# A change to a kernel

A Trainium2 kernel in raw Bass. Each change is traced through the code before it is run; then its result is given, and at the end why.

## The inputs

From the reference program:

~~~python
kernel_name = 'mk_gnn_preln_d1_gnn_r32_5e6e5a'
_drawn_inputs = setup_inputs
def setup_inputs(seed: int=0):
    np.random.seed(seed)
    _w = jnp.asarray
    def _rec_inputs():
        import jax
        import jax.numpy as jnp
        _gk = jax.random.key(seed)
        x = -0.0003713 + 1 * jax.random.normal(jax.random.fold_in(_gk, 1), (50000, 256), jnp.float32)
        src = jax.random.randint(jax.random.fold_in(_gk, 2), (25000,), 0, 50000, jnp.int32)
        dst = jnp.minimum((50000 * jax.random.uniform(jax.random.fold_in(_gk, 3), (25000,)) ** 2.0).astype(jnp.int32), 49999)
        _o = jnp.argsort(dst, stable=True)
        src = src[_o]
        dst = dst[_o]
        edge_attr_256 = -6.47781e-05 + 0.999943 * jax.random.normal(jax.random.fold_in(_gk, 12), (25000, 256), jnp.float32)
        return (x, src, dst, edge_attr_256)
    x, src, dst, edge_attr_256 = _rec_inputs()
    def _L0_gnn_setup():
        import jax, jax.numpy as jnp
        import numpy as np
        N_NODES = 50000
        N_EDGES = 25000
        DIM2 = 256
        N_TYPES = 256
        N_HEADS = 4
        TEMP = 1.0
        key = jax.random.key(seed)
        ks = jax.random.split(key, 8)
        src_embedding = jax.random.normal(ks[0], (N_NODES, DIM2), jnp.float32)
        edge_embedding = jax.random.normal(ks[1], (N_EDGES, DIM2), jnp.float32)
        src_idx = jax.random.randint(ks[2], (N_EDGES,), 0, N_NODES)
        dst_idx = jax.random.randint(ks[3], (N_EDGES,), 0, N_NODES)
        W_fc = jax.random.normal(ks[4], (N_TYPES, DIM2), jnp.float32) / np.sqrt(DIM2)
        b_fc = jnp.zeros((N_TYPES,), jnp.float32)
        Q = jax.random.normal(ks[5], (N_HEADS, N_TYPES), jnp.float32) / np.sqrt(N_TYPES)
        Wg = jax.random.normal(ks[6], (N_HEADS, N_TYPES), jnp.float32) / np.sqrt(N_TYPES)
        bg = jnp.zeros((N_HEADS,), jnp.float32)
        return {'src_embedding': src_embedding, 'edge_embedding': edge_embedding, 'W_fc': W_fc, 'b_fc': b_fc, 'Q': Q, 'Wg': Wg, 'bg': bg, 'src_idx': src_idx, 'dst_idx': dst_idx}
    _L0_gnn_all = _L0_gnn_setup()
    _L0_gnn_in = {k: v for k, v in _L0_gnn_all.items() if k in ('W_fc', 'b_fc', 'Q', 'Wg', 'bg')}
    del _L0_gnn_all
    return {'x': x, 'src': src, 'dst': dst, 'edge_attr_256': edge_attr_256, 'L0_gnn_W_fc': _L0_gnn_in['W_fc'], 'L0_gnn_b_fc': _L0_gnn_in['b_fc'], 'L0_gnn_Q': _L0_gnn_in['Q'], 'L0_gnn_Wg': _L0_gnn_in['Wg'], 'L0_gnn_bg': _L0_gnn_in['bg']}
def setup_inputs(seed=0):
    import zlib
    import numpy as np
    out = dict(_drawn_inputs(seed))
    spreads = {'L0_gnn_b_fc': (0.0, 0.737), 'L0_gnn_bg': (0.0, 0.8)}
    factors = {'L0_gnn_Q': 6.237, 'L0_gnn_Wg': 8.0}
    for name, (base, spread) in spreads.items():
        noise = np.random.default_rng([zlib.crc32(name.encode()), seed]).standard_normal(out[name].shape)
        drawn = base * np.exp(spread * noise) if base else spread * noise
        out[name] = jnp.asarray(drawn.astype(out[name].dtype))
    for name, factor in factors.items():
        out[name] = (out[name] * factor).astype(out[name].dtype)
    return out
~~~

## The kernel

This version passes the check below. Parts that the changes do not touch are left out, as marked.

~~~python
from contextlib import ExitStack
import concourse.bass as bass
from concourse import mybir
F32 = mybir.dt.float32
I32 = mybir.dt.int32
ALU = mybir.AluOpType
ACT = mybir.ActivationFunctionType
AX = mybir.AxisListType
P = 128
BIG = 1.0e30
LN_EPS = 1e-5
BODY = 16
LEAD = 7
ADD_LAG, TURN_LAG, RELU_LAG, MUL_LAG, OUT_LAG = 1, 2, 3, 4, 6
def gnn_layer(nc, x, src, dst, edge_attr, w_fc, b_fc, q_w, g_w, b_g, out):
    N, D = x.shape
    E = src.shape[0]
    T = w_fc.shape[0]
    H = q_w.shape[0]
    K = 2 * H
    C = 2 * H + 1
    KD, KT = D // P, T // P
    TILES = -(-E // P)
    LAST = E - (TILES - 1) * P
    BLK = -(-TILES // P)
    TP = BLK * P
    NODES = -(-N // P)
# ... lines 28 to 30 left out
    NT = T + K
    RING = 124
    QUADS = -(-TILES // 4)
    STAGE = 8
    SPILL = TILES - RING - STAGE
    BEHIND = 12
    TURNS_IN = (0, 1, 6)
    assert RING % 4 == 0 and SPILL % STAGE == 0 and SPILL <= RING and TILES % 4 == 0
    GROUP = 4
    GROUPS = -(-NODES // GROUP)
    STEPS = TILES + NODES - 1
    AHEAD = 12
    HALF = AHEAD // 2
    TURNS = STEPS // AHEAD
# ... lines 45 to 49 left out
    SLOTS = POS // 4
    assert STEPS % HALF and HALF % 3 == 0 and STEPS + AHEAD < 1024 and GROUPS < 128 and POS <= 16
    assert all((j * 683) >> 13 == j // POS for j in range(NODES))
    FULL = N // (GROUP * P)
    assert GROUPS == FULL + 1 and FULL % 2 == 1
    LAST_WHOLE = (N - FULL * GROUP * P) // P
    XS, YS = 4, 4
# ... lines 57 to 61 left out
    with ExitStack() as ctx:
        def sb(name, shape, dt=F32):
            return ctx.enter_context(nc.sbuf_tensor(name, shape, dt))
        def sem(name):
            return ctx.enter_context(nc.semaphore(name))
        bank = ctx.enter_context(nc.psum_tensor("bank", [P, 8, 512], F32))
        p_keep = sb("p_keep", [P, RING + STAGE, T])
        arena = sb("arena", [P, 10240])
        logits = sb("logits", [P, TP, K])
        w_all = sb("w_all", [P, KD, NT])
        bias = sb("bias", [P, NT])
        ident = sb("ident", [P, P])
        ones = sb("ones", [P, P])
        step_tile = sb("step_tile", [P, STEPS])
        rel = sb("rel", [P, STEPS])
        wgt = sb("wgt", [P, STEPS])
        dst_f = sb("dst_f", [P, BLK, P])
        idx = sb("idx", [P, TP], I32)
        spread = sb("spread", [P, AHEAD, P])
        zero = sb("zero", [P, 1])
        stats = sb("stats", [P, BODY, 6])
        mv = sb("mv", [P, BODY, 2])
        rstd = sb("rstd", [P, BODY])
# ... lines 85 to 90 stand in the diff
        node_i = sb("node_i", [P, BLK], I32)
        path = sb("path", [P, HALVES, WORDS], I32)
        path_of = path[0:1, :, :].rearrange("p t w -> p (t w)")
        few = sb("few", [P, 2 * P], I32)
        needs_of, done_of, free_of = few[0:1, :], few[32:33, :], few[64:65, :]
        o = 0
        xg = arena[:, o:o + BODY * D].rearrange("p (t d) -> p t d", d=D); o += BODY * D
        ea = arena[:, o:o + BODY * D].rearrange("p (t d) -> p t d", d=D); o += BODY * D
# ... lines 99 to 117 stand in the diff
        o = 0
        w_nat = tail[:, o:o + KT * D].rearrange("p (c d) -> p c d", c=KT); o += KT * D
        b_rep = tail[:, o:o + KT * P].rearrange("p (c e) -> p c e", c=KT); o += KT * P
        q_t = tail[:, o:o + KT * K].rearrange("p (c k) -> p c k", c=KT); o += KT * K
        qg = tail[0:K, o:o + T]; o += T
        b_col = tail[:, o:o + KT]; o += KT
        before = tail[:, o:o + BLK * STEPS].rearrange("p (b s) -> p b s", b=BLK); o += BLK * STEPS
# ... lines 125 to 133 left out
        assert o <= 32 * T, o
        src_i = p_keep[:, RING - 34, :].rearrange("p (b e) -> p b e", b=BLK).bitcast(I32)
        dst_i = p_keep[:, RING - 33, :].rearrange("p (b e) -> p b e", b=BLK).bitcast(I32)
        pads_set = sem("pads_set")
        src_in, dst_in, w_in = sem("src_in"), sem("dst_in"), sem("w_in")
# ... lines 139 to 145 stand in the diff
        dve_step, pool_step = sem("dve_step"), sem("pool_step")
        gathered = [sem(f"gathered{k}") for k in range(BODY)]
        ea_in = [sem(f"ea_in{k}") for k in range(4)]
        stats_done, mv_done = sem("stats_done"), sem("mv_done")
        std_done, rstd_done, norm_ready = sem("std_done"), sem("rstd_done"), sem("norm_ready")
# ... lines 151 to 158 stand in the diff
        p_ready, zeroed = sem("p_ready"), sem("zeroed")
        reloaded = [sem("reloaded0"), sem("reloaded1")]
        sig_done, summed = sem("sig_done"), sem("summed")
        x_in = [sem(f"x_in{k}") for k in range(XS)]
        x_pool = [sem(f"x_pool{k}") for k in range(XS)]
        stored = [sem(f"stored{k}") for k in range(YS)]
        def rows_of(t):
            return LAST if t == TILES - 1 else P
        def x_row(t):
            return p_keep[0:rows_of(t), t, :] if t < RING else xg[0:rows_of(t), t % BODY, :]
        bound_by_shape = "the slot is below RING + STAGE and the place below POS by how the table is made"
# ... lines 170 to 176 stand in the diff
                whole = (TILES - 1) * P
                sp.dma_start(tile[:, 0, :], dram[0:P * P].rearrange("(t e) -> t e", e=P)).then_inc(done_, 16)
                sp.dma_start(tile[0:TILES - 1 - P, 1, :],
# ... lines 180 to 185 stand in the diff
            with nc.allow_non_contiguous_dma(reason="one column of biases, once"):
                sp.dma_start(b_col, b_fc.rearrange("(c p) -> p c", p=P)).then_inc(w_in, 16)
            sp.dma_start(bias[:, 0:T], b_fc.rearrange("(a n) -> a n", a=1).broadcast_to([P, T])).then_inc(w_in, 16)
            sp.dma_start(bg_b[:, :], b_g.rearrange("(a n) -> a n", a=1).broadcast_to([P, H])).then_inc(w_in, 16)
            ea_rows = edge_attr[0:(TILES - 1) * P, :].rearrange("(t p) d -> p t d", p=P)
            def load_ea(quad):
                if quad >= 4:
                    sp.wait_ge(added, 4 * quad - BODY + 4)
                to = ea[:, 4 * (quad % 4):4 * (quad % 4) + 4, :]
                if quad < QUADS - 1:
                    sp.dma_start(to, ea_rows[:, 4 * quad:4 * quad + 4, :]).then_inc(ea_in[quad % 4], 16)
                else:
                    sp.dma_start(to[:, 0:3, :], ea_rows[:, 4 * quad:4 * quad + 3, :]).then_inc(ea_in[quad % 4], 16)
                    sp.dma_start(to[0:LAST, 3, :], edge_attr[(TILES - 1) * P:E, :]).then_inc(ea_in[quad % 4], 16)
# ... lines 200 to 224 left out
            sp.wait_ge(reloaded[0], 16)
            sp.sem_inc(p_ready, 4)
            with sp.Fori(1, SPILL // 8) as pair:
                reload(2 * pair, 0)
                sp.wait_ge(reloaded[1], 16 * pair)
                sp.sem_inc(p_ready, 4)
                reload(2 * pair + 1, 1)
                sp.wait_ge(reloaded[0], 16 * pair + 16)
                sp.sem_inc(p_ready, 4)
            sp.wait_ge(reloaded[1], 16 * (SPILL // 8))
            sp.sem_inc(p_ready, 4 + STAGE)
        @block.gpsimd
# ... lines 237 to 242 stand in the diff
                               pattern=[[-1, P]], channel_multiplier=1).then_inc(const_set, 1)
            pool.memset(ones[:, :], 1.0).then_inc(const_set, 1)
            pool.iota(count_i, pattern=[[1, STEPS]], base=0, channel_multiplier=0).then_inc(const_set, 1)
            pool.iota(tile_i[:, :], pattern=[[P, BLK]], base=0, channel_multiplier=1).then_inc(const_set, 1)
            pool.memset(eps[:, :], LN_EPS).then_inc(const_set, 1)
            pool.memset(zero[:, :], 0.0).then_inc(const_set, 1)
            pool.memset(path[0:1, HALVES - 1, :], GROUPS).then_inc(const_set, 1)
            pool.memset(logits[:, TILES - 1:TP, :], 0.0).then_inc(const_set, 1)
# ... lines 251 to 280 left out
            for g in range(FULL - FULL % 4, GROUPS):
                slot = g % 4
# ... lines 283 to 290 left out
                ins = pool.tensor_tensor(yout[:, slot, 0:whole, :], yout[:, slot, 0:whole, :],
                                         xin[:, slot, 0:whole, :], ALU.add)
                if g == FULL:
# ... lines 294 to 296 left out
                    ins = pool.tensor_tensor(yout[0:left, slot, whole, :], yout[0:left, slot, whole, :],
# ... lines 298 to 300 left out
        def _(act):
            def normalize(t):
# ... lines 303 to 306 left out
                nc.scalar.activation(u[0:n, t % 4, :], x_row(t), ACT.Relu, bias=negmr[0:n, m:m + 1],
                                     scale=rstd[0:n, m:m + 1]).then_inc(ln_done, 1)
# ... lines 309 to 316 left out
            def root(t):
                m = t % BODY
                act.wait_ge(mv_done, t + 4)
                nc.scalar.activation(rstd[:, m:m + 4], mv[:, m:m + 4, 1], ACT.Sqrt, bias=eps[:, 0:1]).then_inc(std_done, 1)
            act.wait_ge(const_set, 8)
            for k in range(4 - LEAD, TILES + RELU_LAG):
                if 0 <= k < TILES:
                    normalize(k)
                if 0 <= k - RELU_LAG:
# ... lines 326 to 348 stand in the diff
                              x[FULL * GROUP * P:last_row, :].rearrange("(t p) d -> p t d", p=P)
                              ).then_inc(x_in[slot], 16)
                act.dma_start(xin[0:N % P, slot, LAST_WHOLE, :], x[last_row:N, :]).then_inc(x_in[slot], 16)
            def places(z, n):
                return bank[:, 2 * z:2 * z + 2, :].rearrange("p b (h t) -> p (b h) t", h=2)[:, 0:n, :]
            def sigmoid(g, k, steps):
                act.wait_ge(stepped, steps)
                nc.scalar.activation(yout[:, k % YS, :, :], places(k % SLOTS, GROUP), ACT.Sigmoid).then_inc(sig_done, 1)
            def steps_of(three):
                word = act.value_load(done_of[:, bass.ds(three, 1)], min_val=0, max_val=(1 << 30) - 1)
                return word & 1023, (word >> 10) & 1023, word >> 20
# ... lines 360 to 367 stand in the diff
                if k >= YS:
                    act.wait_ge(stored[k % YS], 16 * (k // YS))
                sigmoid(k, k, steps[k % 3])
                act.wait_ge(sig_done, k + 1)
# ... lines 372 to 401 left out
            slot = FULL % YS
            act.wait_ge(stored[slot], 16 * (FULL // YS))
            act.wait_ge(stepped, STEPS + AHEAD)
            last = places(FULL % SLOTS, LAST_WHOLE + 1)
# ... lines 406 to 416 left out
        def _(pe):
            pe.wait_ge(const_set, 8)
            pe.wait_ge(src_f32, 1)
            for b in range(BLK):
                last = nc.tensor.transpose(bank[:, 6, b * P:(b + 1) * P], src_f[:, b, :], ident[:, :])
            last.then_inc(src_turned, 1)
            pe.wait_ge(w_in, 96)
            for c in range(KD):
                for t in range(KT):
                    last = nc.tensor.transpose(bank[:, 7, c * T + t * P:c * T + (t + 1) * P],
                                               w_nat[:, t, c * P:(c + 1) * P], ident[:, :])
            last.then_inc(w_turned, 1)
            for t in range(KT):
                last = nc.tensor.transpose(bank[:, 5, t * K:(t + 1) * K], qg[:, t * P:(t + 1) * P],
# ... lines 431 to 434 left out
            for c in range(KD + 1):
                for t in range(KT):
                    lhs = b_rep[:, t, :] if c == KD else w_nat[:, t, c * P:(c + 1) * P]
                    last = nc.tensor.matmul(bank[:, 4, c * K:(c + 1) * K], lhs, q_t[:, t, :],
                                            start=(t == 0), stop=(t == KT - 1))
            last.then_inc(wq_done, 1)
            def by_step(rows, sel, b0, done_sem):
                for n, cols in ((0, slice(0, 512)), (1, slice(512, STEPS))):
                    for b in range(BLK):
                        last = nc.tensor.matmul(bank[:, b0 + n, 0:cols.stop - cols.start], rows(b), sel[:, b, cols],
                                                start=(b == 0), stop=(b == BLK - 1))
                last.then_inc(done_sem, 1)
# ... lines 447 to 455 left out
            def turn(t):
# ... lines 457 to 460 left out
                for c in range(KD):
                    last = nc.tensor.transpose(bank[:, TURNS_IN[t % len(TURNS_IN)], c * P:c * P + n],
                                               u[0:n, t % 4, c * P:(c + 1) * P], ident[0:n, 0:n])
                last.then_inc(turned, 1)
            def multiply(t):
# ... lines 466 to 469 left out
                for c in range(KD):
                    last = nc.tensor.matmul(bank[0:n, 2 + t % 4, 0:NT], msg_t[:, t % 4, c, 0:n], w_all[:, c, :],
                                            start=(c == 0), stop=(c == KD - 1))
                last.then_inc(multiplied, 1)
# ... lines 474 to 476 left out
                if 0 <= k - MUL_LAG:
                    multiply(k - MUL_LAG)
            pe.wait_ge(p_out, TILES)
            for k in range(K):
# ... lines 481 to 510 stand in the diff
                _, words = nc.values_load_multi_w_load_instructions(
                    path_of[:, bass.ds(half * WORDS, WORDS)], engines=[mybir.EngineType.PE], min_val=0,
                    max_val=(RING + STAGE) * T, skip_runtime_bounds_check_because=bound_by_shape)
                for k in range(n):
# ... lines 515 to 531 left out
        def _(dve):
            steps = [0]
            def then(ins):
                steps[0] += 1
                ins.then_inc(dve_step, 1)
                dve.wait_ge(dve_step, steps[0])
# ... lines 538 to 552 left out
            v.tensor_copy(q_t, bank[:, 5, 0:KT * K].rearrange("p (c k) -> p c k", c=KT)).then_inc(q_t_ready, 1)
# ... lines 554 to 559 left out
            for b in range(BLK):
                v.tensor_scalar(before[:, b, :], count_f[:, :], step_of[:, b:b + 1], None, ALU.is_gt)
                v.tensor_scalar(ended[:, b, :], count_f[:, GROUP:GROUP * P + GROUP:GROUP], node_of[:, b:b + 1], None,
                                ALU.is_gt)
                ins = v.tensor_scalar(diag[:, b, :], ident[:, :], step_of[:, b:b + 1], None, ALU.mult)
            then(ins)
# ... lines 566 to 572 stand in the diff
            then(v.tensor_copy(step_tile[:, :], flat[:, 0:STEPS]))
            for b in range(BLK):
                ins = v.tensor_scalar(sel_0[:, b, :], step_tile[:, :], tile_f[:, b:b + 1], None, ALU.is_equal)
            then(ins)
            dve.sem_inc(sel_ready, 1)
# ... lines 578 to 624 left out
            def evict(t):
                n = rows_of(t)
                if t < RING:
                    to = p_keep[:, t, :]
                else:
                    slot = RING + (t - RING) % STAGE
                    to = p_keep[:, slot, :]
# ... lines 632 to 644 left out
            def invert(t):
                m, c = t % BODY, t // 4 + 1
                dve.wait_ge(std_done, c)
                v.reciprocal(rstd[:, m:m + 4], rstd[:, m:m + 4]).then_inc(rstd_done, 1)
                dve.wait_ge(rstd_done, c)
                v.scalar_tensor_tensor(negmr[:, m:m + 4], mv[:, m:m + 4, 0], -1.0, rstd[:, m:m + 4],
                                       ALU.mult, ALU.mult).then_inc(norm_ready, 1)
            for k in range(-LEAD, TILES + OUT_LAG):
# ... lines 653 to 655 left out
                    add_edge(k - ADD_LAG)
                if 0 <= k - OUT_LAG:
                    evict(k - OUT_LAG)
                if (k + LEAD) % 4 == 3 and k + LEAD < TILES:
# ... lines 660 to 786 stand in the diff
                for k in range(k0, k0 + n):
                    v.tensor_scalar(spread[:, k, :], bank[:, 7, P:2 * P], rel[:, bass.ds(s0 + k, 1)],
                                    wgt[:, bass.ds(s0 + k, 1)], ALU.is_equal, ALU.mult).then_inc(spread_ready, 1)
            def need(n):
# ... lines 791 to 797 stand in the diff
            s0 = TURNS * AHEAD
            need(2 * TURNS)
            spreads(s0, 0, HALF)
            dve.wait_ge(p_ready, TILES)
# ... lines 802 to 822 left out
~~~

## The check

Each version is built for the chip and then run in the instruction-level simulator with its race detector on. The run must end, and the outputs must be finite and agree with the reference within bounds. A version can fail by a data race, a semaphore race, a deadlock, NaN or inf, wrong values, a read of memory that it has not written, or a refusal by the build. The simulator fills memory that was never written with NaN and refuses most reads of bytes that still belong to an earlier tile.

## Change 1, to the kernel above

~~~diff
--- before.py
+++ after.py
@@ -85,6 +85,8 @@
         negmr = sb("negmr", [P, BODY])
         eps = sb("eps", [P, 1])
         bg_b = sb("bg_b", [P, H])
+        next_i = sb("next_i", [P, BLK, 2], I32)
+        next_f = sb("next_f", [P, BLK, 2])
         tile_f = sb("tile_f", [P, BLK])
         tile_i = sb("tile_i", [P, BLK], I32)
         node_of = sb("node_of", [P, BLK])
@@ -99,19 +101,55 @@
         u = arena[:, o:o + 4 * D].rearrange("p (t d) -> p t d", d=D); o += 4 * D
         msg_t = arena[:, o:o + 4 * D].rearrange("p (t c e) -> p t c e", c=KD, e=P); o += 4 * D
         assert o <= 10240
-        o = 0
         RW = BLK * P
-        val = arena[:, o:o + C * RW].rearrange("p (k e) -> p k e", k=C); o += C * RW
+        o = XS * GROUP * D
         run = arena[:, o:o + C * RW].rearrange("p (k e) -> p k e", k=C); o += C * RW
         tot = arena[:, o:o + C * RW].rearrange("p (k e) -> p k e", k=C); o += C * RW
-        flag = arena[:, o:o + 6 * RW].rearrange("p (k e) -> p k e", k=6); o += 6 * RW
-        row_b = arena[0:C, o:o + 6 * (TP + 1)].rearrange("p (k t) -> p k t", k=6); o += 6 * (TP + 1)
-        carry = arena[:, o:o + BLK * 2 * C].rearrange("p (b s k) -> p b s k", b=BLK, s=2); o += BLK * 2 * C
-        assert o <= 10240
-        row_a = logits[0:C, :, :].rearrange("p t k -> p (t k)")[:, 0:7 * (TP + 1)].rearrange("p (k t) -> p k t", k=7)
-        sel_1 = arena[:, C * RW:C * RW + BLK * STEPS].rearrange("p (b s) -> p b s", b=BLK)
-        assert BLK * STEPS <= C * RW
-        ends = tot[:, 0, 0:BLK * 2 * C].rearrange("p (b s k) -> p b s k", b=BLK, s=2)
+        joins = arena[:, o:o + RW + 1]; o += RW + 1
+        neg = arena[:, o:o + RW + 1]; o += RW + 1
+        in_first = arena[:, o:o + RW]; o += RW
+        in_last = arena[:, o:o + RW]; o += RW
+        end = arena[:, o:o + RW]; o += RW
+        def small(base, o, *dims):
+            n = 1
+            for d in dims:
+                n *= d
+            flat_ = base[:, o:o + n]
+            names = "abcd"[:len(dims)]
+            if len(dims) > 1:
+                flat_ = flat_.rearrange("p (" + " ".join(names) + ") -> p " + " ".join(names),
+                                        **{k: d for k, d in zip(names[1:], dims[1:])})
+            return flat_, o + n
+        cm, o = small(arena, o, BLK, 2)
+        one_node, o = small(arena, o, BLK)
+        wc, o = small(arena, o, BLK, 2)
+        cneg, o = small(arena, o, BLK, 2)
+        wneg, o = small(arena, o, BLK)
+        keep_cols, o = small(arena, o, BLK, 2, C)
+        far_m, o = small(arena, o, BLK, 2, H)
+        m_all, o = small(arena, o, BLK, 2, H)
+        ex, o = small(arena, o, BLK, 2, H)
+        dg, o = small(arena, o, BLK, 2)
+        mn, o = small(arena, o, BLK, 2, H)
+        mx, o = small(arena, o, BLK, 2)
+        assert o <= 10240, o
+        after_rows = logits[:, :, :].rearrange("p t k -> p (t k)")
+        top = after_rows[:, 0:H * RW].rearrange("p (k e) -> p k e", k=H)
+        o = H * RW
+        chain = after_rows[0:C, o:o + 2 * (TP + 1)].rearrange("p (s t) -> p s t", s=2)
+        chain_pads = after_rows[0:C, o:o + 2 * (TP + 1):2 * (TP + 1) - 1]; o += 2 * (TP + 1)
+        own, o = small(after_rows, o, BLK, 2, C)
+        far, o = small(after_rows, o, BLK, 2, C)
+        far_w, o = small(after_rows, o, BLK, 2, C)
+        se, o = small(after_rows, o, BLK, 2)
+        gain, o = small(after_rows, o, BLK, 2, H)
+        assert o <= TP * K, o
+        sel_1 = after_rows[:, 0:BLK * STEPS].rearrange("p (b s) -> p b s", b=BLK)
+        assert BLK * STEPS <= H * RW + 2 * (TP + 1)
+        spare = spread[:, :, :].rearrange("p k n -> p (k n)")
+        w_run = spare[:, 0:H * RW].rearrange("p (k e) -> p k e", k=H)
+        keep_neg = spare[0:C, H * RW:H * RW + 2 * TP].rearrange("p (s t) -> p s t", s=2)
+        keep_row = wgt[0:C, 0:2 * TP].rearrange("p (s t) -> p s t", s=2)
         xin = arena[:, 0:XS * GROUP * D].rearrange("p (s q d) -> p s q d", s=XS, q=GROUP)
         yout = arena[:, XS * GROUP * D:(XS + YS) * GROUP * D].rearrange("p (s q d) -> p s q d", s=YS, q=GROUP)
         tail = p_keep[:, RING - 32:RING, :].rearrange("p t d -> p (t d)")
@@ -139,7 +177,7 @@
         const_set = sem("const_set")
         src_f32, src_turned, idx_ready = sem("src_f32"), sem("src_turned"), sem("idx_ready")
         w_turned, qg_turned, q_t_ready, b_ready = sem("w_turned"), sem("qg_turned"), sem("q_t_ready"), sem("b_ready")
-        wq_done, w_ready = sem("wq_done"), sem("w_ready")
+        wq_done = sem("wq_done")
         before_ready, lo_summed, sel_ready = sem("before_ready"), sem("lo_summed"), sem("sel_ready")
         rel_summed = sem("rel_summed")
         tables_ready = sem("tables_ready")
@@ -151,8 +189,11 @@
         ln_done, added, turned, relu_done = sem("ln_done"), sem("added"), sem("turned"), sem("relu_done")
         multiplied, p_out, padded = sem("multiplied"), sem("p_out"), sem("padded")
         spilled = [sem("spilled0"), sem("spilled1")]
-        rows_turned, ends_turned, carries_ready = sem("rows_turned"), sem("ends_turned"), sem("carries_ready")
-        totals_ready, carries_turned = sem("totals_ready"), sem("carries_turned")
+        next_in = sem("next_in")
+        rows_turned, rows_read = sem("rows_turned"), sem("rows_read")
+        keep_ready, keep_turned, keep_set = sem("keep_ready"), sem("keep_turned"), sem("keep_set")
+        ends_ready, ends_turned = sem("ends_ready"), sem("ends_turned")
+        chain_ready, chain_turned = sem("chain_ready"), sem("chain_turned")
         diff_ready, exp_done = sem("diff_ready"), sem("exp_done")
         c_ready, wgt_summed, wgt_ready = sem("c_ready"), sem("wgt_summed"), sem("wgt_ready")
         spread_ready, stepped = sem("spread_ready"), sem("stepped")
@@ -170,7 +211,7 @@
         block = ctx.enter_context(nc.Block())
         @block.sync
         def _(sp):
-            sp.wait_ge(pads_set, 2)
+            sp.wait_ge(pads_set, 3)
             for half in range(2):
                 sp.sem_inc(spilled[half], 16)
             for dram, tile, done_ in ((src, src_i, src_in), (dst, dst_i, dst_in)):
@@ -180,6 +221,15 @@
                              dram[P * P:whole].rearrange("(t e) -> t e", e=P)).then_inc(done_, 16)
                 sp.dma_start(tile[TILES - 1 - P:TILES - P, 1, 0:LAST],
                              dram[whole:E].rearrange("(t e) -> t e", t=1)).then_inc(done_, 16)
+            with nc.allow_non_contiguous_dma(reason="one node for each tile, twice, once"):
+                ends_of = dst[0:(TILES - 1) * P].rearrange("(t e) -> t e", e=P)
+                sp.dma_start(next_i[1:P, 0, 0:1], ends_of[0:P - 1, P - 1:P]).then_inc(next_in, 16)
+                sp.dma_start(next_i[0:TILES - P, 1, 0:1], ends_of[P - 1:TILES - 1, P - 1:P]).then_inc(next_in, 16)
+                sp.dma_start(next_i[0:P, 0, 1:2], ends_of[1:P + 1, 0:1]).then_inc(next_in, 16)
+                sp.dma_start(next_i[0:TILES - 2 - P, 1, 1:2], ends_of[P + 1:TILES - 1, 0:1]).then_inc(next_in, 16)
+                last_tile = (TILES - 1) * P
+                sp.dma_start(next_i[TILES - 2 - P:TILES - 1 - P, 1, 1:2],
+                             dst[last_tile:last_tile + 1].rearrange("(t e) -> t e", e=1)).then_inc(next_in, 16)
             sp.dma_start(w_nat, w_fc.rearrange("(c p) d -> p c d", p=P)).then_inc(w_in, 16)
             sp.dma_start(qg[0:H, :], q_w).then_inc(w_in, 16)
             sp.dma_start(qg[H:K, :], g_w).then_inc(w_in, 16)
@@ -237,6 +287,7 @@
         def _(pool):
             pool.memset(src_i, 0).then_inc(pads_set, 1)
             pool.memset(dst_i, PAD).then_inc(pads_set, 1)
+            pool.memset(next_i[:, :, :], -1).then_inc(pads_set, 1)
             pool.memset(ident[:, :], 0.0).then_inc(pool_step, 1)
             pool.wait_ge(pool_step, 1)
             pool.affine_select(out=ident[:, :], in_=ident[:, :], compare_op=ALU.not_equal, fill=1.0, base=0,
@@ -326,23 +377,35 @@
                     relu(k - RELU_LAG)
                 if (k + LEAD) % 4 == 0 and k + LEAD - 4 < TILES:
                     root(k + LEAD - 4)
+            x_rows = x[0:FULL * GROUP * P, :].rearrange("(t p) d -> p t d", p=P)
+            def load_x(g, slot):
+                act.dma_start(xin[:, slot, :, :], x_rows[:, bass.ds(g * GROUP, GROUP), :]).then_inc(x_in[slot], 16)
+            act.wait_ge(ln_done, TILES)
+            for g in range(XS):
+                load_x(g, g)
+            act.wait_ge(keep_turned, 1)
+            turned_keep = bank[0:C, 5, :].rearrange("p (s t) -> p s t", s=2)
+            nc.scalar.activation(keep_row, turned_keep, ACT.Copy).then_inc(keep_set, 1)
+            nc.scalar.activation(keep_neg, turned_keep, ACT.Copy, scale=BIG, bias=-BIG).then_inc(keep_set, 1)
             act.wait_ge(diff_ready, 1)
-            nc.scalar.activation(val[:, 0:H, :], val[:, 0:H, :], ACT.Exp).then_inc(exp_done, 1)
+            nc.scalar.activation(w_run, w_run, ACT.Exp).then_inc(exp_done, 1)
             act.wait_ge(diff_ready, 2)
-            nc.scalar.activation(run[:, H:K, :], run[:, H:K, :], ACT.Exp).then_inc(exp_done, 1)
+            nc.scalar.activation(ex, ex, ACT.Exp).then_inc(exp_done, 1)
+            act.wait_ge(diff_ready, 3)
+            nc.scalar.activation(run[:, 0:H, :], run[:, 0:H, :], ACT.Exp).then_inc(exp_done, 1)
+            act.wait_ge(diff_ready, 4)
+            nc.scalar.activation(mn, mn, ACT.Exp).then_inc(exp_done, 1)
             def clear(z):
                 nc.scalar.activation(bank[:, 2 * z:2 * z + 2, :], zero[:, 0:1].unsqueeze(2).broadcast_to([P, 2, 512]),
                                      ACT.Copy).then_inc(zeroed, 1)
             nc.scalar.activation(eps[:, 0:1], zero[:, 0:1], ACT.Sigmoid)
+            act.wait_ge(rows_read, 1)
             for z in range(SLOTS):
                 clear(z)
             act.wait_ge(tables_ready, 1)
             act.wait_ge(wgt_ready, 1)
-            x_rows = x[0:FULL * GROUP * P, :].rearrange("(t p) d -> p t d", p=P)
             o_rows = out[0:FULL * GROUP * P, :].rearrange("(t p) d -> p t d", p=P)
             last_row = (FULL * GROUP + LAST_WHOLE) * P
-            def load_x(g, slot):
-                act.dma_start(xin[:, slot, :, :], x_rows[:, bass.ds(g * GROUP, GROUP), :]).then_inc(x_in[slot], 16)
             def load_last_x():
                 slot = FULL % XS
                 act.dma_start(xin[:, slot, 0:LAST_WHOLE, :],
@@ -360,8 +423,6 @@
             def store(g, slot):
                 act.wait_ge(summed, g + 1)
                 act.dma_start(o_rows[:, bass.ds(g * GROUP, GROUP), :], yout[:, slot, :, :]).then_inc(stored[slot], 16)
-            for g in range(XS):
-                load_x(g, g)
             for k in range(PERIOD):
                 if k % 3 == 0:
                     steps = steps_of(k // 3)
@@ -481,30 +542,41 @@
                 for b in range(BLK):
                     last = nc.tensor.transpose(bank[:, k // 2, (k % 2) * TP + b * P:(k % 2) * TP + (b + 1) * P],
                                                logits[:, b * P:(b + 1) * P, k], ident[:, :])
-            last.then_inc(rows_turned, 1)
-            def turn_ends(cols, m, count):
-                pe.wait_ge(totals_ready, count)
+                if k % H == H - 1:
+                    last.then_inc(rows_turned, 1)
+            def turn_ends(cols, m, b0):
                 for side in range(2):
                     for b in range(BLK):
-                        last = nc.tensor.transpose(bank[0:m, 5, side * TP + b * P:side * TP + (b + 1) * P],
+                        last = nc.tensor.transpose(bank[0:m, b0, side * TP + b * P:side * TP + (b + 1) * P],
                                                    cols(b, side), ident[:, :])
-                last.then_inc(ends_turned, 1)
-            def turn_carries(m, count):
-                pe.wait_ge(carries_ready, count)
+                return last
+            def turn_chain(m, count):
+                pe.wait_ge(chain_ready, count)
                 for b in range(BLK):
                     for side in range(2):
-                        o = (2 * b + side) * C
-                        last = nc.tensor.transpose(bank[:, 4, o:o + m], row_b[0:m, 3 + side, b * P:(b + 1) * P],
+                        o = 2 * P + (2 * b + side) * C
+                        last = nc.tensor.transpose(bank[:, 7, o:o + m], chain[0:m, side, b * P + side:(b + 1) * P + side],
                                                    ident[0:m, 0:m])
-                last.then_inc(carries_turned, 1)
+                last.then_inc(chain_turned, 1)
             edge_of = lambda b, side: b * P + (P - 1) * side
-            turn_ends(lambda b, side: ends[:, b, side, :], C, 1)
-            turn_ends(lambda b, side: tot[:, 0:H, edge_of(b, side)], H, 2)
-            turn_carries(H, 1)
-            turn_ends(lambda b, side: tot[:, 0:C, edge_of(b, side)], C, 3)
-            turn_carries(C, 2)
+            pe.wait_ge(keep_ready, 1)
+            turn_ends(lambda b, side: keep_cols[:, b, side, :], C, 5).then_inc(keep_turned, 1)
+            pe.wait_ge(ends_ready, 1)
+            turn_ends(lambda b, side: top[:, :, edge_of(b, side)], H, 6).then_inc(ends_turned, 1)
+            turn_chain(H, 1)
+            pe.wait_ge(ends_ready, 2)
+            turn_ends(lambda b, side: own[:, b, side, :], C, 6).then_inc(ends_turned, 1)
+            turn_chain(C, 2)
             pe.wait_ge(c_ready, 1)
-            by_step(lambda b: flag[:, 2, b * P:(b + 1) * P], sel_1, 6, wgt_summed)
+            c_of = lambda b: run[:, 8, b * P:(b + 1) * P]
+            for b in range(BLK):
+                last = nc.tensor.matmul(bank[:, 6, 0:P], c_of(b), sel_1[:, b, 0:P], start=(b == 0), stop=(b == BLK - 1))
+            last.then_inc(wgt_summed, 1)
+            for n, cols in ((6, slice(P, 512)), (7, slice(512, STEPS))):
+                for b in range(BLK):
+                    last = nc.tensor.matmul(bank[:, n, cols.start % 512:cols.stop - 512 * (n - 6)], c_of(b),
+                                            sel_1[:, b, cols], start=(b == 0), stop=(b == BLK - 1))
+            last.then_inc(wgt_summed, 1)
             places = bank[:, :, :].rearrange("p b n -> p (b n)")
             p_rows = p_keep[:, :, :].rearrange("p t d -> p (t d)")
             def steps(half, s0, k0, n):
@@ -566,7 +638,10 @@
             dve.sem_inc(before_ready, 1)
             dve.wait_ge(wq_done, 1)
             v.tensor_copy(w_all[:, :, T:NT], bank[:, 4, 0:KD * K].rearrange("p (c k) -> p c k", c=KD))
-            v.tensor_copy(bias[:, T:NT], bank[:, 4, KD * K:(KD + 1) * K]).then_inc(w_ready, 1)
+            then(v.tensor_copy(bias[:, T:NT], bank[:, 4, KD * K:(KD + 1) * K]))
+            then(v.tensor_tensor(bias[:, T + H:NT], bias[:, T + H:NT], bg_b[:, :], ALU.add))
+            dve.wait_ge(next_in, 80)
+            v.tensor_copy(next_f[:, :, :], next_i[:, :, :])
             dve.wait_ge(lo_summed, 1)
             flat = bank[:, :, :].rearrange("p b n -> p (b n)")
             v.tensor_copy(bank[:, 7, P:2 * P], count_f[:, 0:P])
@@ -660,127 +735,139 @@
                     collect(k + LEAD - 3)
                 if (k + LEAD) % 4 == 1 and 0 <= k + LEAD - 5 < TILES:
                     invert(k + LEAD - 5)
-            same, same_next, end, in_first, in_last, neg = (flag[:, n, :] for n in range(6))
-            per_blk = lambda a: a.rearrange("p (b e) -> p b e", b=BLK)
-            dst_rows = dst_f[:, :, :].rearrange("p b e -> p (b e)")
             dve.wait_ge(turned, TILES)
             dve.wait_ge(multiplied, TILES)
-            v.memset(same, 0.0)
-            then(v.memset(same_next, 0.0))
-            v.tensor_tensor(per_blk(same)[:, :, 1:P], dst_f[:, :, 1:P], dst_f[:, :, 0:P - 1], ALU.is_equal)
-            then(v.tensor_tensor(per_blk(same_next)[:, :, 0:P - 1], dst_f[:, :, 1:P], dst_f[:, :, 0:P - 1],
-                                 ALU.is_equal))
+            same, same_next = joins[:, 0:RW], joins[:, 1:RW + 1]
+            neg_same, neg_next = neg[:, 0:RW], neg[:, 1:RW + 1]
+            per_blk = lambda a: a.rearrange("p (b e) -> p b e", b=BLK)
+            row = lambda k: bank[:, k // 2, (k % 2) * RW:(k % 2 + 1) * RW]
+            at_ends = lambda a, k: a.rearrange("p k (b e) -> p b e k", b=BLK)[:, :, 0:P:P - 1, 0:k]
+            for_b = lambda a: a.unsqueeze(2).broadcast_to([P, BLK, 2])
+            for_k = lambda a, k: a.unsqueeze(3).broadcast_to([P, BLK, 2, k])
+            swap = lambda a: a[:, :, ::-1, :]
+            v.memset(joins[:, 0:RW + 1:P], 0.0)
+            then(v.tensor_tensor(per_blk(same)[:, :, 1:P], dst_f[:, :, 1:P], dst_f[:, :, 0:P - 1], ALU.is_equal))
+            v.memset(tot[:, 0, :], 1.0)
+            v.tensor_scalar(neg, joins, 1.0, BIG, ALU.subtract, ALU.mult)
+            v.tensor_tensor(cm, next_f[:, :, :], dst_f[:, :, 0:P:P - 1], ALU.is_equal)
+            then(v.tensor_tensor(one_node, dst_f[:, :, 0], dst_f[:, :, P - 1], ALU.is_equal))
+            then(v.tensor_tensor(wc, cm, for_b(one_node), ALU.mult))
+            v.tensor_copy(keep_cols, for_k(wc, C)).then_inc(keep_ready, 1)
+            dve.wait_ge(rows_turned, 1)
+            for n in range(H):
+                ins = v.tensor_tensor_scan(w_run[:, n, :], neg_same, row(n), 0.0, ALU.add, ALU.max)
+            then(ins)
+            dve.wait_ge(rows_turned, 2)
+            for n in range(H):
+                ins = v.tensor_tensor_scan(top[:, n, ::-1], neg_next[:, ::-1], w_run[:, n, ::-1], -BIG,
+                                           ALU.add, ALU.max)
+            then(ins)
+            dve.sem_inc(ends_ready, 1)
+            v.tensor_tensor(w_run, bank[:, 0:2, :].rearrange("p b (k e) -> p (b k) e", k=2), top, ALU.subtract
+                            ).then_inc(diff_ready, 1)
+            for n in range(H, K):
+                v.tensor_tensor_scan(run[:, n, :], same, row(n), 0.0, ALU.mult, ALU.add)
+            v.tensor_tensor_scan(run[:, K, :], same, tot[:, 0, :], 0.0, ALU.mult, ALU.add).then_inc(rows_read, 1)
+            v.tensor_scalar(cneg, cm, 1.0, BIG, ALU.subtract, ALU.mult)
+            v.tensor_scalar(wneg, one_node, 1.0, BIG, ALU.subtract, ALU.mult)
             v.tensor_scalar(end, same_next, -1.0, 1.0, ALU.mult, ALU.add)
-            v.tensor_scalar(neg, same, 1.0, BIG, ALU.subtract, ALU.mult)
+            def link(k, keeps, pad, ops, count):
+                dve.wait_ge(ends_turned, count)
+                ends = bank[0:k, 6, :].rearrange("p (s t) -> p s t", s=2)
+                v.memset(chain_pads, pad)
+                v.tensor_tensor_scan(chain[0:k, 0, 1:TP + 1], keeps[0:k, 0, :], ends[:, 1, :], pad, *ops)
+                then(v.tensor_tensor_scan(chain[0:k, 1, 0:TP][:, ::-1], keeps[0:k, 1, ::-1], ends[:, 0, ::-1], pad, *ops))
+                dve.sem_inc(chain_ready, 1)
+            from_far = bank[:, 7, 2 * P:2 * P + BLK * 2 * C].rearrange("p (b s k) -> p b s k", b=BLK, s=2)
+            dve.wait_ge(keep_set, 2)
+            link(H, keep_neg, -BIG, (ALU.add, ALU.max), 1)
+            dve.wait_ge(exp_done, 1)
+            for n in range(H):
+                ins = v.tensor_tensor_scan(run[:, n, :], same, w_run[:, n, :], 0.0, ALU.mult, ALU.add)
+            then(ins)
+            then(v.tensor_tensor(run, run, end.unsqueeze(1).broadcast_to([P, C, RW]), ALU.mult))
+            dve.wait_ge(chain_turned, 1)
+            own_top = at_ends(top, H)
+            then(v.tensor_tensor(far_m, from_far[:, :, :, 0:H], for_k(cneg, H), ALU.add))
+            v.tensor_tensor(m_all, own_top, far_m, ALU.max)
+            then(v.tensor_tensor(ex, swap(far_m), for_k(for_b(wneg), H), ALU.add))
+            then(v.tensor_tensor(m_all, m_all, ex, ALU.max))
+            v.tensor_tensor(ex, own_top, m_all, ALU.subtract).then_inc(diff_ready, 1)
+            for n in range(C):
+                ins = v.tensor_tensor_scan(tot[:, n, ::-1], same_next[:, ::-1], run[:, n, ::-1], 0.0,
+                                           ALU.mult, ALU.add)
+            then(ins)
+            dve.wait_ge(exp_done, 2)
+            own_tot = at_ends(tot, C)
+            v.tensor_tensor(own[:, :, :, 0:H], own_tot[:, :, :, 0:H], ex, ALU.mult)
+            then(v.tensor_copy(own[:, :, :, H:C], own_tot[:, :, :, H:C]))
+            dve.sem_inc(ends_ready, 1)
+            over_h = lambda a: a.unsqueeze(1).broadcast_to([P, H, RW])
+            deg = run[:, 8, :]
+            then(v.tensor_scalar(deg, tot[:, K, :], 1.0, None, ALU.max))
+            then(v.reciprocal(deg, deg))
+            then(v.tensor_tensor(run[:, 0:H, :], tot[:, H:K, :], over_h(deg), ALU.mult))
+            link(C, keep_row, 0.0, (ALU.mult, ALU.add), 2)
+            then(v.tensor_tensor(run[:, 4:6, :], run[:, 0:2, :], run[:, 2:4, :], ALU.max))
+            then(v.tensor_tensor(run[:, 4, :], run[:, 4, :], run[:, 5, :], ALU.max))
+            v.tensor_tensor(run[:, 0:H, :], run[:, 0:H, :], over_h(run[:, 4, :]), ALU.subtract).then_inc(diff_ready, 1)
+            dve.wait_ge(chain_turned, 2)
+            flat3 = lambda a: a.rearrange("p b s k -> p (b s) k")
+            flat2 = lambda a: a.rearrange("p b s -> p (b s)")
+            mine = own
+            then(v.tensor_tensor(far, from_far, for_k(cm, C), ALU.mult))
+            v.tensor_tensor(mine, mine, far, ALU.add)
+            then(v.tensor_tensor(far_w, swap(far), for_k(for_b(one_node), C), ALU.mult))
+            then(v.tensor_tensor(mine, mine, far_w, ALU.add))
+            then(v.tensor_scalar(dg, mine[:, :, :, K], 1.0, None, ALU.max))
+            then(v.reciprocal(flat2(dg), flat2(dg)))
+            then(v.tensor_tensor(mn, mine[:, :, :, H:K], for_k(dg, H), ALU.mult))
+            then(v.tensor_reduce(flat2(mx), flat3(mn), AX.X, ALU.max))
+            v.tensor_tensor(mn, mn, for_k(mx, H), ALU.subtract).then_inc(diff_ready, 1)
+            sums, total = tot[:, 0:H, :], run[:, 8, :]
+            pair = lambda a: a.rearrange("p (g k) e -> p g k e", g=2)
+            then(v.tensor_scalar(sums, sums, 1e-9, None, ALU.max))
+            then(v.tensor_tensor(tot[:, 4:6, :], pair(sums)[:, :, 0, :], pair(sums)[:, :, 1, :], ALU.mult))
+            v.tensor_tensor(tot[:, 6, :], tot[:, 4, :], tot[:, 5, :], ALU.mult)
             for b in range(BLK):
-                sl = slice(b * P, (b + 1) * P)
-                v.tensor_scalar(in_first[:, sl], dst_f[:, b, :], dst_f[:, b, 0:1], None, ALU.is_equal)
-                v.tensor_scalar(in_last[:, sl], dst_f[:, b, :], dst_f[:, b, P - 1:P], None, ALU.is_equal)
-                for side in range(2):
-                    c = (P - 1) * side
-                    ins = v.tensor_copy(ends[:, b, side, :], dst_f[:, b, c:c + 1].broadcast_to([P, C]))
-            then(ins)
-            dve.sem_inc(totals_ready, 1)
-            v.memset(val[:, 2 * H, :], 1.0)
-            dve.wait_ge(rows_turned, 1)
-            for g in range(K // 2):
-                ins = v.tensor_copy(val[:, 2 * g:2 * g + 2, :], bank[:, g, :].rearrange("p (k e) -> p k e", k=2))
-            then(ins)
-            first_d, last_d, cont, whole_t, fwd_keep, bwd_keep, first_v = (row_a[:, n, :] for n in range(7))
-            last_v, keep, give, from_left, from_right, cneg = (row_b[:, n, :] for n in range(6))
-            dve.wait_ge(ends_turned, 1)
-            v.tensor_copy(first_d[:, 0:TP], bank[0:C, 5, 0:TP])
-            v.memset(cont, 0.0)
-            v.memset(fwd_keep, 0.0)
-            v.memset(bwd_keep, 0.0)
-            then(v.tensor_copy(last_d[:, 0:TP], bank[0:C, 5, TP:2 * TP]))
-            v.tensor_tensor(cont[:, 1:TP], first_d[:, 1:TP], last_d[:, 0:TP - 1], ALU.is_equal)
-            then(v.tensor_tensor(whole_t[:, 0:TP], first_d[:, 0:TP], last_d[:, 0:TP], ALU.is_equal))
-            v.tensor_tensor(fwd_keep[:, 1:TP], cont[:, 1:TP], whole_t[:, 0:TP - 1], ALU.mult)
-            v.tensor_tensor(bwd_keep[:, 0:TP - 1], cont[:, 1:TP], whole_t[:, 1:TP], ALU.mult)
-            then(v.tensor_scalar(cneg, cont, 1.0, BIG, ALU.subtract, ALU.mult))
-            def over_edges(k, ops, data0):
-                for n in range(k):
-                    ins = v.tensor_tensor_scan(run[:, n, :], data0, val[:, n, :], 0.0, *ops)
+                v.tensor_scalar(sel_1[:, b, :], step_tile[:, :], tile_f[:, b:b + 1], None, ALU.is_equal)
+            dve.wait_ge(exp_done, 3)
+            eg = run[:, 0:H, :]
+            v.tensor_tensor(run[:, 4:8, :], w_run, eg, ALU.mult)
+            then(v.tensor_tensor(tot[:, 7:9, :], run[:, 0:2, :], run[:, 2:4, :], ALU.add))
+            v.tensor_tensor(tot[:, 7, :], tot[:, 7, :], tot[:, 8, :], ALU.add)
+            then(v.tensor_tensor(pair(run[:, 4:8, :]), pair(run[:, 4:8, :]), pair(sums)[:, :, ::-1, :], ALU.mult))
+            dve.wait_ge(exp_done, 4)
+            then(v.tensor_reduce(flat2(se), flat3(mn), AX.X, ALU.add))
+            then(v.tensor_scalar(far[:, :, :, 0:H], mine[:, :, :, 0:H], 1e-9, None, ALU.max))
+            then(v.tensor_tensor(far_m, far[:, :, :, 0:H], for_k(se, H), ALU.mult))
+            v.reciprocal(far_m.rearrange("p b s k -> p (b s k)"), far_m.rearrange("p b s k -> p (b s k)"))
+            then(v.tensor_tensor(m_all, mn, ex, ALU.mult))
+            v.tensor_tensor(gain, m_all, far_m, ALU.mult)
+            then(v.tensor_tensor(tot[:, 6, :], tot[:, 6, :], tot[:, 7, :], ALU.mult))
+            v.reciprocal(tot[:, 6, :], tot[:, 6, :])
+            then(v.tensor_tensor(run[:, 0:2, :], pair(run[:, 4:8, :])[:, :, 0, :], pair(run[:, 4:8, :])[:, :, 1, :], ALU.add))
+            then(v.tensor_tensor(run[:, 2:4, :], run[:, 0:2, :], tot[:, 5:3:-1, :], ALU.mult))
+            v.tensor_tensor(total, run[:, 2, :], run[:, 3, :], ALU.add)
+            by_end = lambda b, side: run[:, 4 + side, b * P:(b + 1) * P]
+            for h in range(H):
+                for b in range(BLK):
+                    for side in range(2):
+                        w_of, g_of = w_run[:, h, b * P:(b + 1) * P], gain[:, b, side, h:h + 1]
+                        if h == 0:
+                            ins = v.tensor_scalar(by_end(b, side), w_of, g_of, None, ALU.mult)
+                        else:
+                            ins = v.scalar_tensor_tensor(by_end(b, side), w_of, g_of, by_end(b, side), ALU.mult, ALU.add)
                 then(ins)
-                then(v.tensor_tensor(run[:, 0:k, :], run[:, 0:k, :], end.unsqueeze(1).broadcast_to([P, k, RW]),
-                                     ALU.mult))
-                for n in range(k):
-                    ins = v.tensor_tensor_scan(tot[:, n, ::-1], same_next[:, ::-1], run[:, n, ::-1], 0.0,
-                                               ALU.mult, ALU.add)
-                then(ins)
-                dve.sem_inc(totals_ready, 1)
-            def over_tiles(k, ops, is_max, count):
-                dve.wait_ge(ends_turned, count + 1)
-                v.tensor_copy(first_v[0:k, 0:TP], bank[0:k, 5, 0:TP])
-                then(v.tensor_copy(last_v[0:k, 0:TP], bank[0:k, 5, TP:2 * TP]))
-                for side in range(2):
-                    r = slice(0, k)
-                    here = slice(1, TP) if side == 0 else slice(0, TP - 1)
-                    there = slice(0, TP - 1) if side == 0 else slice(1, TP)
-                    keeps = (fwd_keep, bwd_keep)[side]
-                    gives = (last_v, first_v)[side]
-                    to = (from_left, from_right)[side]
-                    then(v.memset(give[r, 0:TP], -BIG if is_max else 0.0))
-                    then(v.tensor_tensor(give[r, here], cont[r, 1:TP], gives[r, there], ALU.mult))
-                    if is_max:
-                        then(v.tensor_tensor(give[r, here], give[r, here], cneg[r, 1:TP], ALU.add))
-                        then(v.tensor_scalar(keep[r, 0:TP], keeps[r, 0:TP], 1.0, BIG, ALU.subtract, ALU.mult))
-                        d0 = keep[r, 0:TP]
-                    else:
-                        d0 = keeps[r, 0:TP]
-                    back = slice(None, None, -1 if side else 1)
-                    then(v.tensor_tensor_scan(to[r, 0:TP][:, back], d0[:, back], give[r, 0:TP][:, back],
-                                              -BIG if is_max else 0.0, *ops))
-                dve.sem_inc(carries_ready, 1)
-                dve.wait_ge(carries_turned, count)
-                then(v.tensor_copy(carry[:, :, :, 0:k], bank[:, 4, 0:BLK * 2 * C].rearrange(
-                    "p (b s k) -> p b s k", b=BLK, s=2)[:, :, :, 0:k]))
-                for side in range(2):
-                    mask = (in_first, in_last)[side]
-                    if is_max:
-                        then(v.tensor_scalar(neg, mask, 1.0, BIG, ALU.subtract, ALU.mult))
-                        mask = neg
-                    for n in range(k):
-                        for b in range(BLK):
-                            sl = slice(b * P, (b + 1) * P)
-                            ins = v.scalar_tensor_tensor(tot[:, n, sl], mask[:, sl], carry[:, b, side, n:n + 1],
-                                                         tot[:, n, sl], ALU.add if is_max else ALU.mult,
-                                                         ALU.max if is_max else ALU.add)
-                    then(ins)
-            over_edges(H, (ALU.add, ALU.max), neg)
-            over_tiles(H, (ALU.add, ALU.max), True, 1)
-            v.tensor_tensor(val[:, 0:H, :], val[:, 0:H, :], tot[:, 0:H, :], ALU.subtract).then_inc(diff_ready, 1)
-            dve.wait_ge(exp_done, 1)
-            over_edges(C, (ALU.mult, ALU.add), same)
-            over_tiles(C, (ALU.mult, ALU.add), False, 2)
-            over_h = lambda a: a.unsqueeze(1).broadcast_to([P, H, RW])
-            then(v.tensor_scalar(run[:, 2 * H, :], tot[:, 2 * H, :], 1.0, None, ALU.max))
-            then(v.reciprocal(run[:, 2 * H, :], run[:, 2 * H, :]))
-            then(v.tensor_tensor(run[:, H:K, :], tot[:, H:K, :], over_h(run[:, 2 * H, :]), ALU.mult))
-            for h in range(H):
-                ins = v.tensor_scalar(run[:, H + h, :], run[:, H + h, :], bg_b[:, h:h + 1], None, ALU.add)
-            then(ins)
-            then(v.tensor_tensor(run[:, 0:2, :], run[:, H:H + 2, :], run[:, H + 2:K, :], ALU.max))
-            then(v.tensor_tensor(run[:, 0, :], run[:, 0, :], run[:, 1, :], ALU.max))
-            v.tensor_tensor(run[:, H:K, :], run[:, H:K, :], over_h(run[:, 0, :]), ALU.subtract).then_inc(diff_ready, 1)
-            then(v.tensor_scalar(tot[:, 0:H, :], tot[:, 0:H, :], 1e-9, None, ALU.max))
-            then(v.reciprocal(tot[:, 0:H, :], tot[:, 0:H, :]))
-            then(v.tensor_tensor(tot[:, 0:H, :], tot[:, 0:H, :], val[:, 0:H, :], ALU.mult))
-            dve.wait_ge(exp_done, 2)
-            v.tensor_tensor(tot[:, 0:H, :], tot[:, 0:H, :], run[:, H:K, :], ALU.mult)
-            then(v.tensor_tensor(run[:, 0:2, :], run[:, H:H + 2, :], run[:, H + 2:K, :], ALU.add))
-            then(v.tensor_tensor(run[:, 0, :], run[:, 0, :], run[:, 1, :], ALU.add))
-            then(v.reciprocal(run[:, 0, :], run[:, 0, :]))
-            then(v.tensor_tensor(tot[:, 0:2, :], tot[:, 0:2, :], tot[:, 2:4, :], ALU.add))
-            then(v.tensor_tensor(tot[:, 0, :], tot[:, 0, :], tot[:, 1, :], ALU.add))
-            then(v.tensor_tensor(flag[:, 2, :], tot[:, 0, :], run[:, 0, :], ALU.mult))
             for b in range(BLK):
-                ins = v.tensor_scalar(sel_1[:, b, :], step_tile[:, :], tile_f[:, b:b + 1], None, ALU.is_equal)
-            then(ins)
+                v.tensor_scalar(in_first[:, b * P:(b + 1) * P], dst_f[:, b, :], dst_f[:, b, 0:1], None, ALU.is_equal)
+                v.tensor_scalar(in_last[:, b * P:(b + 1) * P], dst_f[:, b, :], dst_f[:, b, P - 1:P], None, ALU.is_equal)
+            then(v.tensor_tensor(total, total, tot[:, 6, :], ALU.mult))
+            then(v.copy_predicated(total, in_last.bitcast(I32), run[:, 5, :]))
+            then(v.copy_predicated(total, in_first.bitcast(I32), run[:, 4, :]))
             dve.sem_inc(c_ready, 1)
             dve.wait_ge(wgt_summed, 1)
-            then(v.tensor_copy(wgt[:, :], flat[:, 6 * 512:6 * 512 + STEPS]))
+            then(v.tensor_copy(wgt[:, 0:P], flat[:, 6 * 512:6 * 512 + P]))
             dve.sem_inc(wgt_ready, 1)
             def spreads(s0, k0, n):
                 dve.wait_ge(stepped, s0 + k0 + n)
@@ -791,7 +878,12 @@
                 word = dve.value_load(needs_of[:, bass.ds(n, 1)], min_val=257, max_val=(1 << 15) - 1)
                 dve.wait_ge(p_ready, word & 255)
                 dve.wait_ge(zeroed, word >> 8)
-            with dve.Fori(0, TURNS) as turn:
+            for h in range(2):
+                need(h)
+                spreads(0, h * HALF, HALF)
+            dve.wait_ge(wgt_summed, 2)
+            then(v.tensor_copy(wgt[:, P:STEPS], flat[:, 6 * 512 + P:6 * 512 + STEPS]))
+            with dve.Fori(1, TURNS) as turn:
                 for h in range(2):
                     need(2 * turn + h)
                     spreads(turn * AHEAD, h * HALF, HALF)
~~~

### Trace

1. The hunks in order, with N=50000, E=25000, TILES=196, LAST=40, BLK=2, RW=TP=256, H=4, K=8, C=9, STEPS=586:
   - Tiles `next_i` and `next_f`, 16 bytes per partition each.
   - Arena relaid: `run`, `tot`, `joins` and masks from float 4096. Views over `logits` (`top`, `chain`, `own`, `far`, `sel_1`), `spread` (`w_run`, `keep_neg`) and `wgt` (`keep_row`).
   - `w_ready` removed; `next_in`, `rows_read`, `keep_*`, `ends_ready`, `chain_*` added.
   - SP: `pads_set` to 3 and five DMAs into `next_i`. Pool: one more memset.
   - ACT: x loads earlier, the keep copies, four Exps, `rows_read` before the clears.
   - PE: `rows_turned` twice, keep turn in bank 5, ends in bank 6, chain in bank 7, the weight matmul split with two `wgt_summed` increments.
   - DVE: gate bias moved, segment code rewritten, `wgt` copied in two parts, first turn peeled.

2. Space in the views. Arena: `run` 4096..6400, `tot` ..8704, `joins` ..8961, `neg` ..9218, three masks ..9986, small tiles ..10110, under 10240. `logits`: `top` 0..1024, `chain` ..1538, then 36+36+36+4+16 gives 1666, under 2048. `sel_1` needs 1172, under 1538. `spread` holds 1024+512=1536 exactly. The two new tiles hold 32 bytes; `WORDS` is left out, so the total cannot be formed.

3. Are the boundary nodes right? `next_i[1:P,0,0:1]` takes tiles 0..126. `next_i[0:68,1,0:1]` takes tiles 127..194, 68 rows. Side 1 takes tiles 1..128, then 129..194 into partitions 0..65, then tile 195 into partition 66. The rest stays -1. The memset is ordered by `sp.wait_ge(pads_set, 3)`, and five DMAs give 80, the full count at `dve.wait_ge(next_in, 80)`. Closed.

4. Gate bias: `bg_b` is one of six `w_in` DMAs (96). PE waits 96 before the matmuls behind `wq_done`, which DVE awaits. The mean of logits plus bias equals mean plus bias, so moving it keeps the value. Any use of `w_ready` would be in left-out lines; no printed one remains.

5. Early x loads write arena 0..4096, which is `xg`. `act.wait_ge(ln_done, TILES)` follows the last normalize, itself behind the statistics. `run` now starts at 4096, so DVE never touches `xin`. `yout` over `run` is written only after `stepped`, from PE matmuls later than the read of `run[:, 8]`. PE matmuls complete in program order by the Trainium skill's TensorE page. Closed.

6. Scans. `joins` zeros land at 0, 128, 256. `neg_next` is `neg` shifted by one. The forward state with -BIG at a segment start is replaced by the row value; the reverse scan carries the segment maximum back. `top` overwrites `logits` only after `rows_turned` 2. `diff_ready` order is `w_run`, `ex`, gates, `mn`, and ACT waits 1 to 4 in that order. Keep copy: 1 gives BIG-BIG=0, 0 gives -BIG. Closed.

7. Chain. Pads at 1024 and 1537 are `chain[0][0]` and `chain[1][256]`. Side 0 writes t+1 from tile t; side 1 writes t, and PE turns the slice `b*P+side`. For tile 5, left is `chain[0][5]`, right is `chain[1][6]`. The second `link` follows `dve.wait_ge(chain_turned, 1)`, so PE has read the first chain. Bank 6 was read by DVE before `ends_ready` 2, and only then does PE rewrite it. Bank 7 at 256..292 is read after each `chain_turned` and PE is idle there. Closed.

8. Weights. Products: `tot4=s0*s1`, `tot5=s2*s3`, `run0=r0*s1+r1*s0`, times `tot[:, 5:3:-1]` gives `run0*tot5` and `run1*tot4`. Divided by `tot6*tot7`, that is the sum of r/s over the gate sum. Boundary nodes take `w_run*gain`, with `ex` as rescale. Is `far_m` read stale by `gain`? The `then` on `m_all` stands between. `sel_1` covers `chain` after `chain_turned` 2. Arithmetic closes.

9. Clears. ACT writes banks 0 to 5 after `rows_read`, incremented by the last scan, after DVE's reads of banks 0 to 3. Bank 5's keep turn was read by ACT's keep copies; DVE awaits `keep_set` 2 before it raises `diff_ready` to 2, which ACT awaits before the clears. With 12 places, which the 683/8192 assert implies, `SLOTS` is 3. Closed.

10. The split weight sum. PE issues two matmuls into `bank[:, 6, 0:P]` and `last.then_inc(wgt_summed, 1)`. With no wait it continues with `bank[:, 6, 128:512]` twice and `bank[:, 7, 0:74]` twice. DVE, on `dve.wait_ge(wgt_summed, 1)`, runs `v.tensor_copy(wgt[:, 0:P], flat[:, 6 * 512:6 * 512 + P])`, a read of bank 6 on all 128 partitions. Does anything keep PE off bank 6? PE's next wait comes after both groups; DVE's `wgt_summed` 2 wait is after its copy and first spreads. Nothing orders them.

11. Are disjoint columns enough? The values survive: `start` clears written bits, not data. The Trainium skill's PSUM page says a TensorE write and a VectorE read on one bank and quadrant at once raise a collision, even at disjoint columns, and readers mostly get wrong data. Column disjointness does not close it.

12. The same in bank 7: the peeled `spreads(0, h * HALF, HALF)` reads `bank[:, 7, P:2 * P]`, while PE may still write columns 0..74. The former `by_step` incremented once, after both banks, and the steps then wrote only banks 0 to 5, so this overlap is new.

13. The peeled turn otherwise: steps 0..11 need `wgt` columns below 128, copied behind `then`. Step 12 onward starts at `dve.Fori(1, TURNS)`, after the rest is copied. Word indices 0 and 1 then 2 onward match. No cycle of waits appears.

14. Weighing: arithmetic, masks, lifetimes and counts hold as printed. The one fault is bank 6 shared by PE's second group and DVE's copy, met right after `wgt_summed` reaches 1; bank 7 follows. PE streams hundreds of columns from the moment it signals, so overlap is expected rather than marginal. The residual doubt is whether the detector judges by bank or by bytes, since the bytes are disjoint. The forecast is a PSUM bank conflict.

Verdict before the run: it fails with a data race (chance of passing: 39 in 100).

### Result

The version failed with a data race.

~~~text
PsumBankConflict: PSUM bank conflict (core 0): DVE READ(bank) and the earlier PE WRITE(bank) both use PSUM bank 6, partitions 0-31, and nothing orders them: the earlier instruction is PE instruction #850 and engine DVE is only synchronized with PE instructions through #848.
Prior Instruction I-4830 :  PE Matmult out=[dt.float32@bank_set+3200:[[4096, 128], [1, 384]]] in=[dt.float32@logits_set+714:[[2048, 128], [1, 384]], dt.float32@arena_set+6272:[[10240, 128], [1, 128]]] start_tensor_calc=False stop_tensor_calc=True tile_size=(128, 128) tile_position=(0, 0) 
Current Instruction I-7527 : DVE TensorCopy wait:S[wgt_summed]>=1 out=[dt.float32@wgt_set:[[586, 128], [1, 128]]] in=[dt.float32@bank_set+3072:[[4096, 128], [1, 128]]]  update:S[dve_step]++1
~~~

## Trying a fix

Step 10 found it: DVE's copy, I-7527, waits `wgt_summed` 1 and is synchronized through PE #848, while #850, I-4830, writes 384 columns of bank 6. Step 12's bank 7 overlap needs mending too. The repair must put the early columns and late columns in separate banks.

~~~diff
--- before.py
+++ after.py
@@ -571,10 +571,9 @@
             c_of = lambda b: run[:, 8, b * P:(b + 1) * P]
             for b in range(BLK):
-                last = nc.tensor.matmul(bank[:, 6, 0:P], c_of(b), sel_1[:, b, 0:P], start=(b == 0), stop=(b == BLK - 1))
+                last = nc.tensor.matmul(bank[:, 7, 0:P], c_of(b), sel_1[:, b, 0:P], start=(b == 0), stop=(b == BLK - 1))
             last.then_inc(wgt_summed, 1)
-            for n, cols in ((6, slice(P, 512)), (7, slice(512, STEPS))):
-                for b in range(BLK):
-                    last = nc.tensor.matmul(bank[:, n, cols.start % 512:cols.stop - 512 * (n - 6)], c_of(b),
-                                            sel_1[:, b, cols], start=(b == 0), stop=(b == BLK - 1))
+            for b in range(BLK):
+                last = nc.tensor.matmul(bank[:, 6, 0:STEPS - P], c_of(b), sel_1[:, b, P:STEPS],
+                                        start=(b == 0), stop=(b == BLK - 1))
             last.then_inc(wgt_summed, 1)
             places = bank[:, :, :].rearrange("p b n -> p (b n)")
@@ -868,5 +867,5 @@
             dve.sem_inc(c_ready, 1)
             dve.wait_ge(wgt_summed, 1)
-            then(v.tensor_copy(wgt[:, 0:P], flat[:, 6 * 512:6 * 512 + P]))
+            then(v.tensor_copy(wgt[:, 0:P], bank[:, 7, 0:P]))
             dve.sem_inc(wgt_ready, 1)
             def spreads(s0, k0, n):
@@ -883,5 +882,5 @@
                 spreads(0, h * HALF, HALF)
             dve.wait_ge(wgt_summed, 2)
-            then(v.tensor_copy(wgt[:, P:STEPS], flat[:, 6 * 512 + P:6 * 512 + STEPS]))
+            then(v.tensor_copy(wgt[:, P:STEPS], bank[:, 6, 0:STEPS - P]))
             with dve.Fori(1, TURNS) as turn:
                 for h in range(2):
~~~

The first group fills bank 7 columns 0 to 127, complete at `wgt_summed` 1; the counts from column 128 remain. PE then writes only bank 6, whose 458 columns fit in 512, while DVE reads bank 7. DVE reads bank 6 after `wgt_summed` 2, and both increments stay. The peeled turn, the final values and the later reuse of `run` as `yout` have not yet run under the check, so a hidden fault remains the chief risk. Chance of passing: 81 in 100.

The patched version passed the check.

The run confirms that two banks, 7 and then 6, cure the fault; the patched version was not run on a chip. Both increments and the peeled turn stay, so the overlap is kept. "The repair must" is too strong: one signal after both groups would also order the reads, but would give up the split. "PE then writes only bank 6" holds for the second group; the later steps write their places.

## Why change 1 failed

The deciding rule is the one on the Trainium skill's PSUM page: guard by bank and quadrant, not by address. Before the change, `by_step` signalled once, after both banks, so DVE's copy and `spreads` could not meet an open weight matmul. A chip would be exposed too: by that page such an overlap raises an error and readers mostly get wrong data.

The trace in hindsight. The forecast of failure was right. Steps 10 and 11 decided it and hold: 916 more PE columns (2·384 + 2·74) follow the first signal with no wait, and disjoint columns were rejected as protection.

The doubt in step 14, bank or bytes, is settled: the checker judges by bank. Step 12's second overlap, `spreads` reading bank 7 while PE writes its columns 0 to 73, was not reported: the run stopped at the earlier copy. The lines that give `stepped` its first counts are left out, and no message shows that overlap either way. The patched version lacks it, since its second group stays in bank 6. Step 9 took 12 places from an assert because the line for `POS` is left out; that assert holds for 12 alone. Step 4 leaned on left-out lines for `w_ready`; both versions were built without that name, which bears it out.

To carry over. When one matmul result is split so that a reader starts after the first part, check that the parts PE still writes share no PSUM bank and 32-partition quadrant with anything the reader touches before it waits for those parts, constants parked in PSUM included; disjoint columns do not suffice.
